# A change to a kernel

A Trainium2 kernel in raw Bass. Each change is traced through the code before it is run; then its result is given, and at the end why.

## The inputs

From the reference program:

~~~python
kernel_name = 'mk_dlrm_tower_d1_rec_r8_702ea5'
~~~

The reference program's inputs, by name, type and shape:

~~~text
r_dense_x: float32 [2048, 128]
ids: int32 [2048, 26]
tbl_0: float32 [1250, 128]
tbl_1: float32 [12500, 128]
tbl_2: float32 [1250, 128]
tbl_3: float32 [125000, 128]
tbl_4: float32 [1250, 128]
tbl_5: float32 [1250, 128]
tbl_6: float32 [1000, 128]
tbl_7: float32 [1000, 128]
tbl_8: float32 [12500, 128]
tbl_9: float32 [1000, 128]
tbl_10: float32 [1000, 128]
tbl_11: float32 [1000, 128]
tbl_12: float32 [1000, 128]
tbl_13: float32 [1250, 128]
tbl_14: float32 [12500, 128]
tbl_15: float32 [1000, 128]
tbl_16: float32 [1000, 128]
tbl_17: float32 [12500, 128]
tbl_18: float32 [12500, 128]
tbl_19: float32 [1000, 128]
tbl_20: float32 [12500, 128]
tbl_21: float32 [1250, 128]
tbl_22: float32 [1000, 128]
tbl_23: float32 [1250, 128]
tbl_24: float32 [1250, 128]
tbl_25: float32 [12500, 128]
W_top1: float32 [479, 512]
b_top1: float32 [512]
W_top2: float32 [512, 256]
b_top2: float32 [256]
W_top3: float32 [256, 1]
~~~

## The kernel

This version passes the check below. Lines that stand in the diff are not repeated here, as marked.

~~~python
from contextlib import ExitStack
import concourse.bass as bass
from concourse import mybir
F32 = mybir.dt.float32
F32R = mybir.dt.float32r
I32 = mybir.dt.int32
I16 = mybir.dt.int16
ALU = mybir.AluOpType
ACT = mybir.ActivationFunctionType
B, D, F = 2048, 128, 26
NF = F + 1
H1, H2 = 512, 256
P = 128
TILE = P
STEP = 2 * TILE
TILES, STEPS = B // TILE, B // STEP
N1, N2 = H1 // P, H2 // P
OH_FIELDS = (6, 7, 9, 10, 11, 12, 15, 16, 19, 22)
OH_ROWS = 1000
NOH = len(OH_FIELDS)
KT = -(-OH_ROWS // P)
KB = 1
UNIT = 2
UNITS = NOH // UNIT
FILLS = KT // KB
BUFS = 12
GATHERED = tuple(f for f in range(F) if f not in OH_FIELDS)
NG = len(GATHERED)
# ... lines 29 to 37 stand in the diff
GBANKS = GROUPS // BANKG
GCOLS = SM * NF
DQ, DB = 4, 3
LAST_D = DQ * DB + 1
LAST_N = NF // DB
# ... lines 43 to 48 stand in the diff
    return min(P, OH_ROWS - P * k)
def tower_kernel(nc, x, ids_g, ids_oh, gathered, oh_tables, w1_pairs, w1_dense, w2, w3, b1, b2, out):
    ctx = ExitStack()
    with ctx:
        sb = lambda name, shape, dt=F32: ctx.enter_context(nc.sbuf_tensor(name, shape, dt))
        ps = lambda name, shape: ctx.enter_context(nc.psum_tensor(name, shape, F32))
        sem = lambda name: ctx.enter_context(nc.semaphore(name))
        ident = sb("ident", [P, P])
        row_i = sb("row_i", [P, KT], I32)
        row_of = sb("row_of", [P, KT])
        tab = sb("tab", [P, NOH, 2, KT, D], F32R)
        w1_sb = sb("w1_sb", [P, DB + 1, H1])
        w2_sb = sb("w2_sb", [P, N1, H2])
        w3_sb = sb("w3_sb", [P, N2])
# ... lines 63 to 87 stand in the diff
        chunk_l = sem("chunk_l")
        gram_zeroed = sem("gram_zeroed")
        onehot_made = sem("onehot_made")
        onehot_used = sem("onehot_used")
        unit_kept = sem("unit_kept")
        quad_turned = sem("quad_turned")
        quad_kept = sem("quad_kept")
        gram_done = sem("gram_done")
        gram_kept = [sem(f"gram_kept{h}") for h in range(2)]
        turn_out = [sem(f"turn_out{u}") for u in range(2)]
# ... lines 98 to 104 stand in the diff
        w3_done = sem("w3_done")
        y_made = sem("y_made")
# ... lines 107 to 113 stand in the diff
        for n in range(NOH):
            for ks in (range(0, KT // 2), range(KT // 2, KT)):
                chunks.append((n, ks))
        NCHUNKS = len(chunks)
        LOADS = [sum(1 for k in ks if chunk_rows(k) < P) + 1 for n, ks in chunks]
        def stage_of(c):
            return stage[:, 512 * (c % NSTAGE):512 * (c % NSTAGE + 1)]
        def chunk_count(c):
            return 16 * sum(LOADS[b] for b in range(c + 1) if b % NSTAGE == c % NSTAGE)
        def chunk_parts(c):
            n, ks = chunks[c]
            at = stage_of(c)
            full = [k for k in ks if chunk_rows(k) == P]
            at = at.rearrange("p (k d) -> p k d", d=D)
            a, b = full[0], full[-1] + 1
            pieces = [(oh_tables[n][P * a:P * b, :].rearrange("(k p) d -> p k d", p=P), at[:, 0:b - a, :],
                       tab[:, n, 0, a:b, :], tab[:, n, 1, a:b, :])]
            for k in ks:
                r = chunk_rows(k)
                if r < P:
                    pieces.append((oh_tables[n][P * k:P * k + r, :], at[0:r, k - a, :],
                                   tab[0:r, n, 0, k, :], tab[0:r, n, 1, k, :]))
            return pieces
        def unit_at(t, o):
            return t * UNITS + o
        def fill_at(t, o, h):
            return (t * UNITS + o) * FILLS + h
        def quad_at(tile, k):
            return tile * NQ + k
        def by_vector(e, a, b, c0, c1):
# ... lines 144 to 168 stand in the diff
            return ps_g[h % 2][0:P, 0:BANKG * GCOLS].rearrange("p (g c) -> p c g", c=GCOLS)
        @block.gpsimd
        def _(pool):
            nc.gpsimd.memset(ident[:], 0.0).then_inc(consts_made, 1)
            nc.gpsimd.iota(row_i[:], pattern=[[P, KT]], base=0, channel_multiplier=1).then_inc(consts_made, 1)
            pool.wait_ge(consts_made, 2)
            nc.gpsimd.affine_select(out=ident[:], in_=ident[:], compare_op=ALU.not_equal, fill=1.0, base=0,
                                    pattern=[[-1, P]], channel_multiplier=1).then_inc(consts_made, 1)
            def gather(tile):
                u = tile % 2
                if tile < 2:
                    pool.wait_ge(idx_in[tile], 16)
                for k, slots in enumerate(QUADS):
# ... lines 182 to 202 stand in the diff
                fs = slice(UNIT * o, UNIT * (o + 1))
                sp.dma_start(ids_b[:, fs, :], ids_oh[t, fs, :].partition_broadcast(P)).then_inc(ids_in[o], 16)
            def load_chunk(c):
                if c >= NSTAGE:
                    sp.wait_ge(chunk_l, c - NSTAGE + 1)
                for src, at, _, _ in chunk_parts(c):
                    sp.dma_start(at, src).then_inc(chunk_in[c % NSTAGE], 16)
            def load_weights():
                sp.dma_start(w1_sb[0:KZ, 0:DB, :], w1_pairs).then_inc(weights_in, 16)
                sp.dma_start(w1_sb[:, DB, :], w1_dense).then_inc(weights_in, 16)
                sp.dma_start(w2_sb[:], w2).then_inc(weights_in, 16)
            def spread(tile):
                u = tile % 2
                for h in range(2):
                    sp.wait_ge(gram_kept[h], GBANKS // 2 * (tile + 1))
                if tile >= 2:
                    sp.wait_ge(z_in[u], Z_DMAS * 16 * (tile // 2))
                for s in range(S4 // 2 if tile == TILES - 1 else S4):
                    for src, to in strip_out(u, s):
                        sp.dma_start(to, src).then_inc(turn_out[u], 16)
# ... lines 223 to 236 stand in the diff
            sp.dma_start(idx[:, 1:, :], ids_g[:, 1:, :]).then_inc(idx_in[1], 16)
# ... lines 238 to 259 stand in the diff
                    load_ids(t + 2, 2)
# ... lines 261 to 267 stand in the diff
                if t + 1 < STEPS:
                    store_y(t - 1)
# ... lines 270 to 277 stand in the diff
                act.wait_ge(chunk_in[c % NSTAGE], chunk_count(c))
                for _, at, hi, _ in chunk_parts(c):
                    last = nc.scalar.copy(hi, at)
                last.then_inc(chunk_h, 1)
            def keep_unit(t, o):
                n = unit_at(t, o)
                act.wait_ge(onehot_used, fill_at(t, o, FILLS - 1) + 1)
                a = NV + UNIT * o
                nc.scalar.copy(by_vector(t % 2, a, a + UNIT, 0, STEP), ps_o[n % 2][:].rearrange("p f b -> p b f")).then_inc(unit_kept, 1)
            def keep_quad(tile, k):
                m = quad_at(tile, k)
                a, b = QUADS[k][0], QUADS[k][-1] + 1
                cols = TILE * (tile % 2)
                act.wait_ge(quad_turned, m + 1)
                nc.scalar.copy(by_vector(tile // 2 % 2, a, b, cols, cols + TILE), ps_t[m % 2][:, 0:b - a, :].rearrange("p f b -> p b f")
                               ).then_inc(quad_kept, 1)
            def keep_gram(tile):
                if tile:
                    act.wait_ge(turn_out[(tile - 1) % 2], TURN_DMAS * 16 * ((tile + 1) // 2))
                for h in range(1, GBANKS, 2):
                    act.wait_ge(gram_done, GBANKS * tile + h + 1)
                    nc.scalar.copy(gram_of(h), products_of(h)).then_inc(gram_kept[h % 2], 1)
            def layer1(t, bank):
                act.wait_ge(w1_done, 2 * t + bank + 1)
                for i in range(2):
# ... lines 303 to 311 stand in the diff
                    act.wait_ge(w3_done, t)
# ... lines 313 to 361 stand in the diff
                keep_unit(t + 1, 1)
# ... lines 363 to 369 stand in the diff
                layer1(t - 1, 1)
                keep_quad(b, 1)
# ... lines 372 to 395 stand in the diff
            act.wait_ge(z_in[1], Z_DMAS * 16 * (STEPS - 1))
# ... lines 397 to 410 stand in the diff
                dve.wait_ge(chunk_h, c + 1)
                for _, at, hi, lo in chunk_parts(c):
                    last = nc.vector.tensor_tensor(lo, at, f32(hi), ALU.subtract)
                last.then_inc(chunk_l, 1)
            def make(t, o, h):
                n = fill_at(t, o, h)
                if h == 0:
                    dve.wait_ge(ids_in[o], 16 * t + 16)
                if n >= BUFS:
                    dve.wait_ge(onehot_used, n - BUFS + 1)
                for i in range(KB):
                    k = KB * h + i
                    r = chunk_rows(k)
                    last = nc.vector.tensor_scalar(onehot[n % BUFS][0:r, i], ids_b[0:r, UNIT * o:UNIT * (o + 1), :],
                                                   row_of[0:r, k:k + 1], None, ALU.is_equal)
                last.then_inc(onehot_made, 1)
            def makes(t, first, end):
                if t < STEPS:
                    for n in range(first, end):
                        make(t, n // FILLS, n % FILLS)
            def keep_gram(tile):
                if tile:
                    dve.wait_ge(turn_out[(tile - 1) % 2], TURN_DMAS * 16 * ((tile + 1) // 2))
                for h in range(0, GBANKS, 2):
                    dve.wait_ge(gram_done, GBANKS * tile + h + 1)
                    nc.vector.tensor_copy(gram_of(h), products_of(h)).then_inc(gram_kept[h % 2], 1)
# ... lines 437 to 457 stand in the diff
            makes(2, 0, BUFS)
            keep_gram(1)
            for t in range(1, STEPS - 1):
                a, b = 2 * t, 2 * t + 1
                makes(t + 1, BUFS, 3 * FILLS + BUFS)
                keep_gram(a)
                makes(t + 1, 3 * FILLS + BUFS, ALL)
                makes(t + 2, 0, BUFS)
                keep_y(t - 1)
                keep_gram(b)
            t, a, b = STEPS - 1, TILES - 2, TILES - 1
# ... lines 469 to 475 stand in the diff
                n = unit_at(t, o)
                if n >= 2:
                    pe.wait_ge(unit_kept, n - 1)
                if t == 0:
                    pe.wait_ge(chunk_l, 2 * UNIT * (o + 1))
                for h in range(FILLS):
                    m = fill_at(t, o, h)
                    pe.wait_ge(onehot_made, m + 1)
                    for i in range(KB):
                        k = KB * h + i
                        r = chunk_rows(k)
                        for j in range(UNIT):
                            for part in range(2):
                                last = nc.tensor.matmul(
                                    ps_o[n % 2][:, j, :], tab[0:r, UNIT * o + j, part, k, :],
                                    onehot[m % BUFS][0:r, i, j, :], start=(k, j, part) == (0, 0, 0),
                                    stop=(k, j, part) == (KT - 1, UNIT - 1, 1), skip_group_check=True)
                    last.then_inc(onehot_used, 1)
            def quad(tile, k):
# ... lines 495 to 511 stand in the diff
                    for g in range(BANKG):
                        b = cols + S4 * (BANKG * h + g)
                        for q in range(S4 // SM):
                            v = emb[t % 2][:, b + SM * q:b + SM * (q + 1), :].rearrange("p b f -> p (b f)")
                            last = nc.tensor.matmul(ps_g[h % 2][HALF_P * q:HALF_P * q + GCOLS, GCOLS * g:GCOLS * (g + 1)],
                                                    v, v, start=True, stop=True)
# ... lines 518 to 530 stand in the diff
                        pe.wait_ge(weights_in, 48)
                elif t:
# ... lines 533 to 602 stand in the diff
                unit(t + 1, 0)
                quad(a, 1)
                unit(t + 1, 1)
# ... lines 606 to 612 stand in the diff
                layer1(t - 1, 1)
                quad(b, 1)
# ... lines 615 to 642 stand in the diff
    from concourse.bass_utils import run_bass_kernel_spmd
    arrays = {name: np.ascontiguousarray(a) for name, a in inputs.items()}
    ids = arrays.pop("ids")
    assert ids.dtype == np.int32 and max(OH_ROWS, 1) < 1 << 15
# ... lines 647 to 652 stand in the diff
    a, b = np.triu_indices(NF, k=1)
    row[a, b] = row[b, a] = np.arange(pairs)
    vec = np.array(SLOT_OF)
    laid = np.zeros((KZ, DB, H1), w1.dtype)
    for blk in range(DB):
        for q in range(DQ):
            i = np.arange(NF)
            laid[q * NF + i, blk] = w1[row[vec[i], vec[(i + DB * q + blk + 1) % NF]]]
        i = LAST_N * blk + np.arange(LAST_N)
        laid[DQ * NF:, blk] = w1[row[vec[i], vec[(i + LAST_D) % NF]]]
    arrays["w1_pairs"] = laid
    arrays["w1_dense"] = np.ascontiguousarray(w1[pairs:])
    arrays["w2"] = np.ascontiguousarray(arrays.pop("W_top2").reshape(N1, P, H2).transpose(1, 0, 2))
    arrays["w3"] = np.ascontiguousarray(arrays.pop("W_top3").reshape(N2, P).T)
    arrays["b1"] = np.ascontiguousarray(arrays.pop("b_top1").reshape(N1, P).T)
    arrays["b2"] = np.ascontiguousarray(arrays.pop("b_top2").reshape(N2, P).T)
    nc = bacc.Bacc("TRN2", target_bir_lowering=False, num_devices=1, dynamic_dma_scratch_size=8192)
# ... lines 670 to 676 stand in the diff
~~~

## The check

Each version is built for the chip and then run in the instruction-level simulator with its race detector on. The run must end, and the outputs must be finite and agree with the reference within bounds. A version can fail by a data race, a semaphore race, a deadlock, NaN or inf, wrong values, a read of memory that it has not written, or a refusal by the build. The simulator fills memory that was never written with NaN and refuses most reads of bytes that still belong to an earlier tile. The race detector takes semaphore waits and drains, with what follows from them, as order. Queue order serves between TensorE's matmuls and transposes, except in the row-tile case below; on another engine it does not order a compute instruction's write after an earlier compute instruction's read, whatever the distance. It also counts as data races, when nothing orders them, two engines on one PSUM bank and 32-partition quadrant, reads included; two matmuls from different row tiles of one tiling mode into one bank and quadrant; and two Pool instructions in which different Q7 cores both read or both write the same 16 partitions, the cores being counted from each operand's start partition. A wait on an engine's compute instruction covers its earlier compute instructions. Most reads of SBUF or PSUM bytes last written under another tensor's name are refused, padding included.

## Change 1, to the kernel above

~~~diff
--- before.py
+++ after.py
@@ -29,9 +29,9 @@
 NV = NG + 1
 SLOT_OF = (F,) + GATHERED + OH_FIELDS
 QF = 4
-QUADS = [range(a, min(NV, a + QF)) for a in range(0, NV, QF)]
+QUADS = [range(a, a + QF) for a in range(1, NV, QF)]
 NQ = len(QUADS)
-assert NOH % UNIT == 0 and KT % KB == 0
+assert NOH % UNIT == 0 and KT % KB == 0 and NG % QF == 0
 S4, SM, HALF_P = 4, 2, 64
 GROUPS = TILE // S4
 BANKG = 8
@@ -43,6 +43,7 @@
 KZ = DQ * NF + LAST_N
 ROW_J = NF + LAST_D
 Z_DMAS = DQ + DB
+WRAP = NF - LAST_D
 TURN_DMAS = 2 * S4
 assert NF * (NF - 1) // 2 == NF * LAST_D and LAST_N * DB == NF and KZ <= P
 def chunk_rows(k):
@@ -63,25 +64,28 @@
         b1_sb = sb("b1_sb", [P, N1])
         b2_sb = sb("b2_sb", [P, N2])
         idx = sb("idx", [P, TILES, NG], I32)
-        rows = [sb(f"rows{u}", [P, NV, D]) for u in range(2)]
+        xs = [sb(f"xs{e}", [P, STEP]) for e in range(2)]
+        rows = [sb(f"rows{u}", [P, NG, D]) for u in range(2)]
         ids_b = sb("ids_b", [P, NOH, STEP], I16)
         onehot = [sb(f"onehot{r}", [P, KB, UNIT, STEP], F32R) for r in range(BUFS)]
         emb = [sb(f"emb{e}", [P, STEP, NF]) for e in range(2)]
         gram = sb("gram", [P, SM, NF, GROUPS])
-        z = sb("z", [P, 2, S4, DB, GROUPS])
+        z = [sb(f"z{e}", [P, 2, S4, DB, GROUPS]) for e in range(2)]
         h1 = sb("h1", [P, N1, STEP])
         h2 = sb("h2", [P, N2, STEP])
-        y_sb = sb("y_sb", [1, STEP])
+        y_sb = sb("y_sb", [HALF_P + 1, TILE])
         turn = [nc.dram_tensor(f"turn{u}", (S4 * NF, ROW_J * GROUPS), F32) for u in range(2)]
         ps_t = [ps(f"ps_t{i}", [P, QF, TILE]) for i in range(2)]
         ps_g = [ps(f"ps_g{i}", [P, 512]) for i in range(2)]
         ps_o = [ps(f"ps_o{i}", [P, UNIT, STEP]) for i in range(2)]
         ps_l = [ps(f"ps_l{i}", [P, 2, STEP]) for i in range(2)]
         consts_made = sem("consts_made")
+        row_made = sem("row_made")
         small_in = sem("small_in")
         idx_in = [sem(f"idx_in{i}") for i in range(2)]
         ids_in = [sem(f"ids_in{o}") for o in range(UNITS)]
         x_in = [sem(f"x_in{u}") for u in range(2)]
+        x_kept = sem("x_kept")
         rows_in = [[sem(f"rows_in{u}_{k}") for k in range(NQ)] for u in range(2)]
         chunk_in = [sem(f"chunk_in{r}") for r in range(13)]
         chunk_h = sem("chunk_h")
@@ -98,7 +102,7 @@
         z_in = [sem(f"z_in{u}") for u in range(2)]
         weights_in = sem("weights_in")
         w1_done = sem("w1_done")
-        w1_last = sem("w1_last")
+        w1_tail = sem("w1_tail")
         h1_made = sem("h1_made")
         w2_done = sem("w2_done")
         h2_made = sem("h2_made")
@@ -107,7 +111,6 @@
         y_out = sem("y_out")
         block = ctx.enter_context(nc.Block())
         f32 = lambda ap: ap.bitcast(F32)
-        x_t = x.rearrange("(t p) d -> t p d", p=TILE)
         stage = emb[1][:].rearrange("p a b -> p (a b)")
         NSTAGE = 13
         chunks = []
@@ -144,25 +147,27 @@
             return emb[e][:, c0:c1, a:b]
         def x_of(t):
             return emb[t % 2][:].rearrange("p (u g s) f -> p u s g f", u=2, s=S4)[:, :, :, :, 0]
-        def by_strip(ap):
-            return ap.rearrange("p (u s g) -> p u s g", s=S4, g=GROUPS)
         def strip_at(s):
             return HALF_P * (s // SM) + NF * (s % SM), s % SM
         def strip_out(u, s):
             p, c = strip_at(s)
             to = turn[u].ap().rearrange("(s i) n -> s i n", s=S4)
             own = gram[p:p + NF, c].rearrange("p j g -> p (j g)")
-            return [(own, to[s, :, 0:NF * GROUPS]), (own[:, 0:LAST_D * GROUPS], to[s, :, NF * GROUPS:])]
-        def z_back(u):
+            wrap = gram[p + WRAP:p + NF, c].rearrange("p j g -> p (j g)")
+            return [(own, to[s, :, 0:NF * GROUPS]), (wrap[:, 0:LAST_D * GROUPS], to[s, WRAP:, NF * GROUPS:])]
+        def z_back(tile):
             row = ROW_J * GROUPS
-            to = z[:, u].rearrange("p s d g -> p s (d g)")
+            u, e = tile % 2, tile // 2 % 2
+            to = z[e][:, u].rearrange("p s d g -> p s (d g)")
             return [(bass.AP(turn[u], (DB * q + 1) * GROUPS, [[row + GROUPS, NF], [NF * row, S4], [1, DB * GROUPS]]),
                      to[NF * q:NF * (q + 1), :, :]) for q in range(DQ)] + [
                     (bass.AP(turn[u], LAST_D * GROUPS + LAST_N * blk * (row + GROUPS),
                              [[row + GROUPS, LAST_N], [NF * row, S4], [1, GROUPS]]),
-                     z[DQ * NF:KZ, u, :, blk, :]) for blk in range(DB)]
-        def last_bank(n):
-            return (ps_o[0], ps_o[1], ps_t[0], ps_t[1])[n][:].rearrange("p a b -> p (a b)")[:, 0:STEP]
+                     z[e][DQ * NF:KZ, u, :, blk, :]) for blk in range(DB)]
+        def tail_chunk(u, n):
+            if u == 0:
+                return ps_o[0][:].rearrange("p a b -> p (a b)")[:, TILE * n:TILE * (n + 1)]
+            return (ps_o[1], ps_t[0])[n // 2][:, n % 2, 0:TILE]
         def gram_of(h):
             return gram[0:P].rearrange("p s j g -> p (s j) g")[:, :, BANKG * h:BANKG * (h + 1)]
         def products_of(h):
@@ -182,21 +187,18 @@
                     if tile >= 2:
                         pool.wait_ge(quad_turned, quad_at(tile - 2, k) + 1)
                     for v in slots:
-                        if SLOT_OF[v] == F:
-                            continue
                         nc.gpsimd.indirect_dma_start(
-                            out=rows[u][:, v, :], out_offset=None, in_=gathered[GATHERED.index(SLOT_OF[v])],
+                            out=rows[u][:, v - 1, :], out_offset=None, in_=gathered[GATHERED.index(SLOT_OF[v])],
                             in_offset=bass.IndirectOffsetOnAxis(ap=idx[:, tile, v - 1:v], axis=0),
                         ).then_inc(rows_in[u][k], 16)
             for tile in range(TILES):
                 gather(tile)
         @block.sync
         def _(sp):
-            def load_x(tile):
-                u = tile % 2
-                if tile >= 2:
-                    sp.wait_ge(quad_turned, quad_at(tile - 2, 0) + 1)
-                sp.dma_start(rows[u][:, 0, :], x_t[tile]).then_inc(x_in[u], 16)
+            def load_x(t):
+                if t >= 2:
+                    sp.wait_ge(w1_done, 2 * (t - 1))
+                sp.dma_start(xs[t % 2][:], x[t]).then_inc(x_in[t % 2], 16)
             def load_ids(t, o):
                 if t:
                     sp.wait_ge(onehot_made, fill_at(t - 1, o, FILLS - 1) + 1)
@@ -223,14 +225,20 @@
             def fetch_z(tile):
                 u = tile % 2
                 t = tile // 2
-                if t:
-                    sp.wait_ge(w1_done, 2 * t)
+                if t >= 2:
+                    sp.wait_ge(w1_done, 2 * (t - 1))
                 sp.wait_ge(turn_out[u], TURN_DMAS * 16 * (tile // 2 + 1))
-                for src, to in z_back(u)[:DQ] if tile == TILES - 1 else z_back(u):
+                for src, to in z_back(tile)[:DQ] if tile == TILES - 1 else z_back(tile):
                     sp.dma_start(to, src).then_inc(z_in[u], 16)
             def store_y(t):
                 sp.wait_ge(y_made, t + 1)
-                sp.dma_start(out.rearrange("b o -> o b")[:, STEP * t:STEP * (t + 1)], y_sb[:]).then_inc(y_out, 16)
+                for u in range(2):
+                    sp.dma_start(out.rearrange("b o -> o b")[:, STEP * t + TILE * u:STEP * t + TILE * (u + 1)],
+                                 y_sb[HALF_P * u:HALF_P * u + 1, :]).then_inc(y_out, 16)
+            def store_tail(u):
+                sp.wait_ge(y_made, STEPS + u)
+                a = STEP * (STEPS - 1) + TILE * u
+                sp.dma_start(out.rearrange("b o -> o b")[:, a:a + TILE], y_sb[HALF_P * u:HALF_P * u + 1, :]).then_inc(y_out, 16)
             sp.dma_start(idx[:, 0, :], ids_g[:, 0, :]).then_inc(idx_in[0], 16)
             for c in range(4):
                 load_chunk(c)
@@ -238,22 +246,17 @@
             load_x(0)
             for c in range(4, NCHUNKS):
                 load_chunk(c)
-                if c == 12:
-                    load_x(1)
+            load_x(1)
             load_weights()
-            load_x(2)
             for o in range(UNITS):
                 load_ids(1, o)
             spread(0)
             fetch_z(0)
-            load_x(3)
             for o in range(UNITS):
                 load_ids(2, o)
             for t in range(1, STEPS):
                 spread(2 * t - 1)
                 fetch_z(2 * t - 1)
-                if t + 1 < STEPS:
-                    load_x(2 * t + 2)
                 if t + 2 < STEPS:
                     load_ids(t + 2, 0)
                     load_ids(t + 2, 1)
@@ -261,7 +264,7 @@
                 spread(2 * t)
                 fetch_z(2 * t)
                 if t + 1 < STEPS:
-                    load_x(2 * t + 3)
+                    load_x(t + 1)
                 if t + 2 < STEPS:
                     load_ids(t + 2, 3)
                     load_ids(t + 2, 4)
@@ -270,8 +273,9 @@
             spread(TILES - 1)
             fetch_z(TILES - 1)
             store_y(STEPS - 2)
-            store_y(STEPS - 1)
-            sp.wait_ge(y_out, 16 * STEPS)
+            store_tail(0)
+            store_tail(1)
+            sp.wait_ge(y_out, 32 * STEPS)
         @block.scalar
         def _(act):
             def chunk(c):
@@ -303,9 +307,6 @@
                     n = 2 * bank + i
                     nc.scalar.activation(h1[:, n, :], ps_l[bank][:, i, :], ACT.Relu, bias=b1_sb[:, n:n + 1]
                                          ).then_inc(h1_made, 1)
-            def last_layer1(n):
-                act.wait_ge(w1_last, n + 1)
-                nc.scalar.activation(h1[:, n, :], last_bank(n), ACT.Relu, bias=b1_sb[:, n:n + 1]).then_inc(h1_made, 1)
             def layer2(t):
                 act.wait_ge(w2_done, t + 1)
                 if t:
@@ -313,49 +314,61 @@
                 for n in range(N2):
                     last = nc.scalar.activation(h2[:, n, :], ps_l[0][:, n, :], ACT.Relu, bias=b2_sb[:, n:n + 1])
                 last.then_inc(h2_made, 1)
+            def tail_layer1(u):
+                for half in range(2):
+                    act.wait_ge(w1_tail, 2 * u + (half if u else 1) + 1)
+                    for n in range(2 * half, 2 * half + 2):
+                        nc.scalar.activation(h1[:, n, TILE * u:TILE * (u + 1)], tail_chunk(u, n), ACT.Relu,
+                                             bias=b1_sb[:, n:n + 1]).then_inc(h1_made, 1)
+            def tail_layer2(u):
+                act.wait_ge(w2_done, STEPS + u)
+                act.wait_ge(w3_done, STEPS - 1 + u)
+                for n in range(N2):
+                    last = nc.scalar.activation(h2[:, n, TILE * u:TILE * (u + 1)], ps_l[0][:, n, TILE * u:TILE * (u + 1)],
+                                                ACT.Relu, bias=b2_sb[:, n:n + 1])
+                last.then_inc(h2_made, 1)
+            def keep_x(t):
+                act.wait_ge(x_in[t % 2], 16 * (t // 2 + 1))
+                nc.scalar.copy(x_of(t), xs[t % 2][:].rearrange("p (u s g) -> p u s g", s=S4, g=GROUPS)).then_inc(x_kept, 1)
             for o in range(UNITS):
                 fs = slice(UNIT * o, UNIT * (o + 1))
                 act.dma_start(ids_b[:, fs, :], ids_oh[0, fs, :].partition_broadcast(P)).then_inc(ids_in[o], 16)
             for dst, src in ((b1_sb, b1), (b2_sb, b2), (w3_sb, w3)):
                 act.dma_start(dst[:], src).then_inc(small_in, 16)
-            act.wait_ge(consts_made, 2)
-            nc.scalar.copy(row_of[:], row_i[:]).then_inc(consts_made, 1)
-            act.wait_ge(small_in, 48)
             def chunks_to(a, b):
                 for c in range(a, b):
                     chunk(c)
-            chunks_to(0, 4)
+            chunks_to(0, 6)
+            keep_x(0)
+            chunks_to(6, 10)
+            keep_unit(0, 0)
             keep_quad(0, 0)
-            chunks_to(4, 6)
-            keep_unit(0, 0)
-            chunks_to(6, 8)
+            chunks_to(10, 14)
+            keep_unit(0, 1)
             keep_quad(0, 1)
-            chunks_to(8, 11)
-            keep_unit(0, 1)
+            chunks_to(14, 17)
             keep_quad(0, 2)
-            chunks_to(11, 15)
             keep_unit(0, 2)
+            chunks_to(17, NCHUNKS)
             keep_quad(0, 3)
-            keep_quad(0, 4)
-            chunks_to(15, 19)
+            keep_unit(0, 3)
             keep_quad(1, 0)
-            keep_unit(0, 3)
-            chunks_to(19, NCHUNKS)
             keep_unit(0, 4)
             keep_gram(0)
             keep_quad(1, 1)
             act.wait_ge(chunk_l, NCHUNKS)
             keep_unit(1, 0)
+            keep_unit(1, 1)
             keep_quad(1, 2)
-            keep_unit(1, 1)
+            keep_unit(1, 2)
             keep_quad(1, 3)
-            keep_unit(1, 2)
-            keep_quad(1, 4)
             keep_unit(1, 3)
             keep_unit(1, 4)
             keep_gram(1)
+            act.wait_ge(small_in, 48)
             for t in range(1, STEPS - 1):
                 a, b = 2 * t, 2 * t + 1
+                keep_x(t)
                 keep_quad(a, 0)
                 keep_unit(t + 1, 0)
                 keep_quad(a, 1)
@@ -363,7 +376,6 @@
                 keep_quad(a, 2)
                 keep_unit(t + 1, 2)
                 keep_quad(a, 3)
-                keep_quad(a, 4)
                 layer1(t - 1, 0)
                 keep_gram(a)
                 keep_quad(b, 0)
@@ -372,24 +384,22 @@
                 keep_unit(t + 1, 3)
                 keep_quad(b, 2)
                 layer2(t - 1)
+                keep_unit(t + 1, 4)
                 keep_quad(b, 3)
-                keep_unit(t + 1, 4)
-                keep_quad(b, 4)
                 keep_gram(b)
             t, a, b = STEPS - 1, TILES - 2, TILES - 1
-            keep_quad(a, 0)
-            keep_quad(a, 1)
-            keep_quad(a, 2)
-            keep_quad(a, 3)
-            keep_quad(a, 4)
+            keep_x(t)
+            for k in range(NQ):
+                keep_quad(a, k)
             keep_gram(a)
+            layer1(t - 1, 0)
+            layer1(t - 1, 1)
             keep_quad(b, 0)
             keep_quad(b, 1)
-            layer1(t - 1, 0)
+            layer2(t - 1)
             keep_quad(b, 2)
-            layer1(t - 1, 1)
+            tail_layer1(0)
             keep_quad(b, 3)
-            keep_quad(b, 4)
             keep_gram(b)
             for h in range(2):
                 act.wait_ge(gram_kept[h], GBANKS // 2 * TILES)
@@ -397,14 +407,13 @@
             for s in range(S4 // 2, S4):
                 for src, to in strip_out(1, s):
                     act.dma_start(to, src).then_inc(turn_out[1], 16)
-            layer2(t - 1)
-            act.wait_ge(w1_done, 2 * t)
+            act.wait_ge(w1_done, 2 * (t - 1))
             act.wait_ge(turn_out[1], TURN_DMAS * 16 * STEPS)
-            for src, to in z_back(1)[DQ:]:
+            for src, to in z_back(TILES - 1)[DQ:]:
                 act.dma_start(to, src).then_inc(z_in[1], 16)
-            for n in range(N1):
-                last_layer1(n)
-            layer2(t)
+            tail_layer2(0)
+            tail_layer1(1)
+            tail_layer2(1)
         @block.vector
         def _(dve):
             def chunk(c):
@@ -437,21 +446,33 @@
             def keep_y(t):
                 dve.wait_ge(w3_done, t + 1)
                 if t:
-                    dve.wait_ge(y_out, 16 * t)
-                nc.vector.tensor_copy(y_sb[:].rearrange("p (u g s) -> p u s g", g=GROUPS, s=S4),
-                                      by_strip(ps_l[1][0:1, 0, :])).then_inc(y_made, 1)
+                    dve.wait_ge(y_out, 32 * t)
+                for u in range(2):
+                    last = by_item(u)
+                last.then_inc(y_made, 1)
+            def by_item(u):
+                p = HALF_P * u
+                return nc.vector.tensor_copy(y_sb[p:p + 1, :].rearrange("p (g s) -> p s g", s=S4),
+                                             ps_l[1][p:p + 1, 0, 0:TILE].rearrange("p (s g) -> p s g", s=S4))
+            def keep_tail(u):
+                dve.wait_ge(w3_done, STEPS + u)
+                if u == 0:
+                    dve.wait_ge(y_out, 32 * (STEPS - 1))
+                by_item(u).then_inc(y_made, 1)
+            dve.wait_ge(consts_made, 2)
+            nc.vector.tensor_copy(row_of[:], row_i[:]).then_inc(row_made, 1)
             for i in range(2):
                 nc.vector.memset(ps_g[i][:], 0.0).then_inc(gram_zeroed, 1)
-            dve.wait_ge(consts_made, 4)
+            dve.wait_ge(row_made, 1)
             per = NCHUNKS // UNITS
             ALL = UNITS * FILLS
-            makes(0, 0, BUFS)
+            makes(0, 0, FILLS)
             for c in range(per):
                 chunk(c)
             for c in range(per, NCHUNKS):
+                n = FILLS // per * c
+                makes(0, n, n + FILLS // per)
                 chunk(c)
-                n = BUFS + FILLS // per * (c - per)
-                makes(0, n, min(ALL, n + FILLS // per))
             makes(1, 0, BUFS)
             keep_gram(0)
             makes(1, BUFS, ALL)
@@ -469,7 +490,8 @@
             keep_gram(a)
             keep_gram(b)
             keep_y(t - 1)
-            keep_y(t)
+            keep_tail(0)
+            keep_tail(1)
         @block.tensor
         def _(pe):
             def unit(t, o):
@@ -495,17 +517,15 @@
                 u, m = tile % 2, quad_at(tile, k)
                 if m >= 2:
                     pe.wait_ge(quad_kept, m - 1)
-                if k == 0:
-                    pe.wait_ge(x_in[u], 16 * (tile // 2 + 1))
-                n = sum(1 for v in QUADS[k] if SLOT_OF[v] != F)
-                pe.wait_ge(rows_in[u][k], 16 * n * (tile // 2 + 1))
+                pe.wait_ge(rows_in[u][k], 16 * QF * (tile // 2 + 1))
                 for i, v in enumerate(QUADS[k]):
-                    last = nc.tensor.transpose(ps_t[m % 2][:, i, :], rows[u][:, v, :], ident[:])
+                    last = nc.tensor.transpose(ps_t[m % 2][:, i, :], rows[u][:, v - 1, :], ident[:])
                 last.then_inc(quad_turned, 1)
             def products(tile):
                 t, cols = tile // 2, TILE * (tile % 2)
                 pe.wait_ge(quad_kept, quad_at(tile, NQ - 1) + 1)
                 pe.wait_ge(unit_kept, unit_at(t, UNITS - 1) + 1)
+                pe.wait_ge(x_kept, t + 1)
                 for h in range(GBANKS):
                     if tile or h >= 2:
                         pe.wait_ge(gram_kept[h % 2], (GBANKS * tile + h) // 2)
@@ -518,13 +538,12 @@
                     last.then_inc(gram_done, 1)
             def w1_part(n, blk):
                 return w1_sb[0:P if blk == DB else KZ, blk, P * n:P * (n + 1)]
-            def z_part(blk, a, b):
-                return z[0:KZ, a:b, :, blk, :].rearrange("p u s g -> p (u s) g")
+            def z_part(t, blk, a, b):
+                return z[t % 2][0:KZ, a:b, :, blk, :].rearrange("p u s g -> p (u s) g")
             def layer1(t, bank):
                 if bank == 0:
                     for u in range(2):
                         pe.wait_ge(z_in[u], Z_DMAS * 16 * (t + 1))
-                    pe.wait_ge(quad_kept, quad_at(2 * t + 1, 0) + 1)
                     if t:
                         pe.wait_ge(h2_made, t)
                     else:
@@ -533,70 +552,78 @@
                     pe.wait_ge(y_made, t)
                 for i in range(2):
                     for blk in range(DB):
-                        nc.tensor.matmul(ps_l[bank][:, i, :], w1_part(2 * bank + i, blk), z_part(blk, 0, 2),
+                        nc.tensor.matmul(ps_l[bank][:, i, :], w1_part(2 * bank + i, blk), z_part(t, blk, 0, 2),
                                          start=blk == 0, stop=False)
-                    last = nc.tensor.matmul(by_strip(ps_l[bank][:, i, :]), w1_part(2 * bank + i, DB), x_of(t),
+                    last = nc.tensor.matmul(ps_l[bank][:, i, :], w1_part(2 * bank + i, DB), xs[t % 2][:],
                                             start=False, stop=True)
                 last.then_inc(w1_done, 1)
-            def last_layer1():
-                t = STEPS - 1
+            def tail_x(u):
                 for n in range(N1):
-                    nc.tensor.matmul(by_strip(last_bank(n)), w1_part(n, DB), x_of(t), start=True, stop=False,
-                                     skip_group_check=True)
-                pe.wait_ge(z_in[0], Z_DMAS * 16 * STEPS)
+                    nc.tensor.matmul(tail_chunk(u, n), w1_part(n, DB), xs[(STEPS - 1) % 2][:, TILE * u:TILE * (u + 1)],
+                                     start=n == 0 or (u, n) == (1, 2), stop=False, skip_group_check=True)
+            def tail_z(u):
+                pe.wait_ge(z_in[u], Z_DMAS * 16 * STEPS)
                 for n in range(N1):
                     for blk in range(DB):
-                        nc.tensor.matmul(last_bank(n)[:, 0:TILE], w1_part(n, blk), z_part(blk, 0, 1),
-                                         start=False, stop=False, skip_group_check=True)
-                pe.wait_ge(z_in[1], Z_DMAS * 16 * STEPS)
-                for n in range(N1):
-                    for blk in range(DB):
-                        last = nc.tensor.matmul(last_bank(n)[:, TILE:STEP], w1_part(n, blk), z_part(blk, 1, 2),
+                        last = nc.tensor.matmul(tail_chunk(u, n), w1_part(n, blk), z_part(STEPS - 1, blk, u, u + 1),
                                                 start=False, stop=blk == DB - 1, skip_group_check=True)
-                    last.then_inc(w1_last, 1)
+                    if n % 2:
+                        last.then_inc(w1_tail, 1)
             def layer2(t):
-                if t == STEPS - 1:
-                    pe.wait_ge(h2_made, t)
                 for c in range(N1):
-                    pe.wait_ge(h1_made, 4 * t + (c + 1 if t == STEPS - 1 else max(c + 1, 2)))
+                    pe.wait_ge(h1_made, N1 * t + max(c + 1, 2))
                     for n in range(N2):
                         last = nc.tensor.matmul(ps_l[0][:, n, :], w2_sb[:, c, P * n:P * (n + 1)], h1[:, c, :],
                                                 start=(c, n) == (0, 0), stop=(c, n) == (N1 - 1, N2 - 1),
                                                 skip_group_check=True)
                 last.then_inc(w2_done, 1)
+            def tail_layer2(u):
+                pe.wait_ge(h2_made, STEPS - 1 + u)
+                cols = slice(TILE * u, TILE * (u + 1))
+                for c in range(N1):
+                    pe.wait_ge(h1_made, N1 * (STEPS - 1 + u) + c + 1)
+                    for n in range(N2):
+                        last = nc.tensor.matmul(ps_l[0][:, n, cols], w2_sb[:, c, P * n:P * (n + 1)], h1[:, c, cols],
+                                                start=(c, n) == (0, 0), stop=(c, n) == (N1 - 1, N2 - 1),
+                                                skip_group_check=True)
+                last.then_inc(w2_done, 1)
+            def outputs(us):
+                for n in range(N2):
+                    for u in us:
+                        last = nc.tensor.matmul(ps_l[1][HALF_P * u:HALF_P * u + 1, 0, 0:TILE], w3_sb[:, n:n + 1],
+                                                h2[:, n, TILE * u:TILE * (u + 1)], start=n == 0, stop=n == N2 - 1,
+                                                skip_group_check=True)
+                last.then_inc(w3_done, 1)
             def layer3(t):
                 pe.wait_ge(h2_made, t + 1)
-                if t == STEPS - 1:
-                    pe.wait_ge(y_made, t)
-                for n in range(N2):
-                    last = nc.tensor.matmul(ps_l[1][0:1, 0, :], w3_sb[:, n:n + 1], h2[:, n, :],
-                                            start=n == 0, stop=n == N2 - 1)
-                last.then_inc(w3_done, 1)
-            pe.wait_ge(consts_made, 4)
+                outputs(range(2))
+            def tail_layer3(u):
+                pe.wait_ge(h2_made, STEPS + u)
+                pe.wait_ge(y_made, STEPS - 1 + u)
+                outputs([u])
+            pe.wait_ge(consts_made, 3)
             pe.wait_ge(gram_zeroed, 2)
-            pe.wait_ge(small_in, 48)
+            unit(0, 0)
             quad(0, 0)
-            unit(0, 0)
+            unit(0, 1)
             quad(0, 1)
-            unit(0, 1)
             quad(0, 2)
             unit(0, 2)
             quad(0, 3)
-            quad(0, 4)
+            unit(0, 3)
             quad(1, 0)
-            unit(0, 3)
             unit(0, 4)
             products(0)
             quad(1, 1)
             unit(1, 0)
+            unit(1, 1)
             quad(1, 2)
-            unit(1, 1)
+            unit(1, 2)
             quad(1, 3)
-            unit(1, 2)
-            quad(1, 4)
             unit(1, 3)
             unit(1, 4)
             products(1)
+            pe.wait_ge(small_in, 48)
             for t in range(1, STEPS - 1):
                 a, b = 2 * t, 2 * t + 1
                 quad(a, 0)
@@ -606,7 +633,6 @@
                 quad(a, 2)
                 unit(t + 1, 2)
                 quad(a, 3)
-                quad(a, 4)
                 layer1(t - 1, 0)
                 products(a)
                 quad(b, 0)
@@ -615,28 +641,31 @@
                 unit(t + 1, 3)
                 quad(b, 2)
                 layer2(t - 1)
+                unit(t + 1, 4)
                 quad(b, 3)
-                unit(t + 1, 4)
-                quad(b, 4)
                 layer3(t - 1)
                 products(b)
             t, a, b = STEPS - 1, TILES - 2, TILES - 1
             for k in range(NQ):
                 quad(a, k)
             products(a)
+            layer1(t - 1, 0)
+            layer1(t - 1, 1)
             quad(b, 0)
             quad(b, 1)
-            layer1(t - 1, 0)
+            layer2(t - 1)
+            tail_x(0)
             quad(b, 2)
-            layer1(t - 1, 1)
+            layer3(t - 1)
+            tail_z(0)
             quad(b, 3)
-            quad(b, 4)
             products(b)
-            layer2(t - 1)
-            layer3(t - 1)
-            last_layer1()
-            layer2(t)
-            layer3(t)
+            tail_x(1)
+            tail_layer2(0)
+            tail_layer3(0)
+            tail_z(1)
+            tail_layer2(1)
+            tail_layer3(1)
 def kernel(**inputs):
     import numpy as np
     import concourse.bacc as bacc
@@ -647,6 +676,8 @@
     low = ids.view(np.int16).reshape(B, F, 2)[:, list(OH_FIELDS), 0]
     arrays["ids_oh"] = np.ascontiguousarray(low.reshape(STEPS, STEP, NOH).transpose(0, 2, 1))
     arrays["ids_g"] = np.ascontiguousarray(ids[:, list(GATHERED)].reshape(TILES, P, NG).transpose(1, 0, 2))
+    x = arrays.pop("r_dense_x").reshape(STEPS, 2, GROUPS, S4, D)
+    arrays["x"] = np.ascontiguousarray(x.transpose(0, 4, 1, 3, 2).reshape(STEPS, D, STEP))
     w1 = arrays.pop("W_top1")
     pairs = NF * (NF - 1) // 2
     row = np.zeros((NF, NF), np.int64)
@@ -670,7 +701,7 @@
     ap = {name: nc.dram_tensor(name, a.shape, mybir.dt.from_np(a.dtype), kind="ExternalInput").ap()
           for name, a in arrays.items()}
     out = nc.dram_tensor("y", (B, 1), F32, kind="ExternalOutput").ap()
-    tower_kernel(nc, ap["r_dense_x"], ap["ids_g"], ap["ids_oh"], [ap[f"tbl_{f}"] for f in GATHERED],
+    tower_kernel(nc, ap["x"], ap["ids_g"], ap["ids_oh"], [ap[f"tbl_{f}"] for f in GATHERED],
                  [ap[f"tbl_{f}"] for f in OH_FIELDS], ap["w1_pairs"], ap["w1_dense"],
                  ap["w2"], ap["w3"], ap["b1"], ap["b2"], out)
     return run_bass_kernel_spmd(nc, [arrays], core_ids=[0]).results[0]["y"]
~~~

### Trace

**Step 1. Inventory.**
- QUADS start at slot 1: `range(1, 17, 4)`, so four full quads and NQ = 4. `WRAP` = 27-13 = 14.
- SBUF: `xs` is new, `rows` has 16 slots, `z` is doubled, `y_sb` is [65,128]. Semaphores `row_made`, `x_kept`, `w1_tail` are new.
- `strip_out` writes wrap columns for rows 14..26 only. `z_back(tile)` picks `z[e]`. `tail_chunk` replaces `last_bank`.
- Pool: gathers go to `v - 1`. SP: `load_x` per step, a looser `fetch_z` wait, `store_y` as two DMAs, `store_tail`.
- ACT: `keep_x`, tail layers, new order, `row_of` moved away, `small_in` wait later.
- DVE: `row_of` copy, `by_item`, `keep_tail`, prologue interleave.
- PE: `xs` as moving operand, halved tail, outputs on partitions 0 and 64, new order.
- Host: `x` laid out as (step, D, u, s, g).

**Step 2. Space.** Bytes per partition: ident 512, row_i and row_of 64, tab 81920, w1 8192, w2 4096, w3/b1/b2 32, idx 1024, xs 2048, rows 16384, ids_b 5120, onehot 24576, emb 55296, gram 6912, z 6144, h1 4096, h2 2048, y 512. The sum is 218976. With 224 KiB active and the 8192 scratch of this build, about 221,000 remain, leaving about 2,000 spare. Rounding of the tiny tensors costs under 100 bytes. PSUM stays at eight banks.

**Step 3. Does z read unwritten DRAM of `turn`?** Row i reads columns i+1..i+12 and i+13. Row 13 reaches 26, which `own` writes. Row 14 reaches 27, and `wrap` begins at row 14. Row 26 reaches 39, the last of 40. Source and destination are both 13 × 416. Every read element is written.

**Step 4. Layout of x.** The host gives columns (u s g) for item u·128+g·4+s. `x_of` views emb's `(u g s)` as u, s, g, so `keep_x` matches. `z_part` and `xs` both carry u, s, g, so the layer 1 sums align. `by_item` turns (s g) into (g s).

**Step 5. `xs` reuse.** `load_x(t)` waits `w1_done >= 2*(t-1)`, which is both banks of layer1(t-2). Is `keep_x(t-2)` covered too? PE products of that step waited `x_kept >= t-1`, so layer1 follows it. PE reads of `xs` have no direct `x_in` wait, but products waited on `x_kept`, and ACT had waited on `x_in`. Load 7 waits 12, after layer1(5), and the SP queue reaches it with z of steps 5 and 6 already requested as far as layer1(5) needs. No cycle results.

**Step 6. emb column 0.** `keep_x(2)` writes emb[0]. ACT's earlier `keep_gram(1)` waited `gram_done >= 8`, the end of products(1). emb[1] is the chunk stage, and `act.wait_ge(chunk_l, NCHUNKS)` precedes `keep_x(1)`. The activation output has three free dimensions on a partition, a legal operand.

**Step 7. z doubled.** fetch_z for step t waits layer1(t-2), which last read `z[t%2]`. Could a later fetch fill an earlier `z_in` count? `spread(tile)` waits `z_in[u] >= 112*(tile//2)` before the next fetch, and ACT does so too (`Z_DMAS * 16 * (STEPS - 1)`) before its part. The final total is 7 DMAs, four on SP and three on ACT. The counts do not mix.

**Step 8. Prologue.** `consts_made` reaches 2 by memset and iota; affine_select adds the third only afterwards. DVE waits 2, copies, then waits `row_made`; PE waits 3 for ident. FILLS = 8, NCHUNKS = 20, per = 4.
- DVE makes 0..7 and does chunks 0..3; then c=4 makes 8,9, c=6 makes 12,13 needing `onehot_used` 1,2. unit(0,0) needs `chunk_l` 4, present.
- c=11 makes 22,23 needing used 12; unit(0,1) needs chunk_l 8 and made 13 by then.
- c=16 needs used 22, in unit(0,2), which needs `unit_kept` 1, chunk_l 12. ACT's keep_unit(0,0) comes after its chunk 9.
- c=19 makes 38,39 needing used 28, in unit(0,3), which needs unit_kept 2 and chunk_l 16. ACT keep_unit(0,1) precedes chunk 14.
- ACT keep_unit(0,2) before chunk 17 needs used 24: made 24 at c=11. quad(0,2) needs quad_kept 1, given earlier.
keep_x(0) needs load_x(0), issued after four chunks. The prologue runs through.

**Step 9. Loop order.** PE and ACT both take unit(t+1,4) before quad(b,3). DVE makes fills 36..39 after keep_gram(a), and products(a) is earlier on PE. At t=1 makes(3,0,12) needs used 120, which is the end of unit(2,4), before layer3(0). Then keep_y(0) and keep_gram(3) follow. ps_t parity is k%2, guarded by `quad_kept >= m-1`.

**Step 10. outputs.** u=0 and u=1 write partitions 0 and 64 of ps_l[1], with one start each. The Trainium skill's PSUM page limits a start's clearing to written quadrants, so the interleaved groups stay independent. Both use a full-row stationary operand, so there is no row-tile clash. DVE reads after `w3_done`; the next bank-1 writer waits `y_made`. y_out: 7·32+2·16 = 256 = 32·8.

**Step 11. Tail banks.** tail_x(0) fills ps_o[0], 4×128 columns, with start at n=0 only; the other chunks find cleared bits and overwrite. Earlier content was kept, since products(a) waited `unit_kept` 40. tail_x(1) uses ps_o[1] and ps_t[0], with starts at n=0 and n=2. quad(b,2) was the last user of ps_t[0], and products(b) waited all quads kept. tail_z adds with start=False and no start in those banks lies between.

ACT reads u=0 only at w1_tail 2, so PE has left the shared bank; u=1 waits 3 and 4 on distinct banks.

**Step 12. Tail counts.** h1_made: 28 after layer1(6), then 29..32 and 33..36, matching `N1*(STEPS-1+u)+c+1`. w2_done 8, 9; h2_made 7 then 8, 9; w3_done 7, 8, 9; y_made 7, 8, 9. All match their waits. tail_layer2(1) clears the bank only after `h2_made >= 8`, when ACT has read it. h1 columns are overwritten after layer2(6), since w1_tail comes later on PE.

**Step 13. Tail deadlock.** tail_z(0) stands before quad(b,3). It needs fetch_z(14), which needs gram of tile 14 and w1_done 12; SP has no earlier wait on tile 15. tail_z(1) needs ACT's DMAs, issued after keep_gram(b) and before `tail_layer2(0)`; products(b) is already ahead of both. keep_y(6) follows keep_gram(b) on DVE, while PE first needs y_made 7 in tail_layer3(0), after products(b). No cycle.

**Step 14. Small constants.** ACT waits `small_in` 48 before its first layer1, PE before its first w3 use. w1 still has `weights_in` 48.

**Step 15. Weighing.** No fault was found. The riskiest new access is the reload of `xs[t%2]`, read by both ACT and PE; `sp.wait_ge(w1_done, 2 * (t - 1))` together with PE's `x_kept` wait closes it. The roughly 2,000 spare bytes leave a small doubt. The forecast is a pass.

Verdict before the run: it passes the check (chance of passing: 86 in 100).

### Result

The version passed the check. It also gave the right result on a Trainium2 chip.

## Why change 1 passed

A near version failed with a semaphore race:

~~~text
SemaphoreRace: DVE (I-1818) waits for semaphore $100 consts_made >= 3, which can be met by DVE (I-1814) (incremented it to 3) and also by Pool (I-55) (incremented it to 4): on hardware the wait may pass after either.
~~~

From that version to this one:

~~~diff
--- before.py
+++ after.py
@@ -81,4 +81,5 @@
         ps_l = [ps(f"ps_l{i}", [P, 2, STEP]) for i in range(2)]
         consts_made = sem("consts_made")
+        row_made = sem("row_made")
         small_in = sem("small_in")
         idx_in = [sem(f"idx_in{i}") for i in range(2)]
@@ -316,5 +317,5 @@
             def tail_layer1(u):
                 for half in range(2):
-                    act.wait_ge(w1_tail, 2 * u + half + 1)
+                    act.wait_ge(w1_tail, 2 * u + (half if u else 1) + 1)
                     for n in range(2 * half, 2 * half + 2):
                         nc.scalar.activation(h1[:, n, TILE * u:TILE * (u + 1)], tail_chunk(u, n), ACT.Relu,
@@ -460,8 +461,8 @@
                 by_item(u).then_inc(y_made, 1)
             dve.wait_ge(consts_made, 2)
-            nc.vector.tensor_copy(row_of[:], row_i[:]).then_inc(consts_made, 1)
+            nc.vector.tensor_copy(row_of[:], row_i[:]).then_inc(row_made, 1)
             for i in range(2):
                 nc.vector.memset(ps_g[i][:], 0.0).then_inc(gram_zeroed, 1)
-            dve.wait_ge(consts_made, 3)
+            dve.wait_ge(row_made, 1)
             per = NCHUNKS // UNITS
             ALL = UNITS * FILLS
@@ -560,5 +561,5 @@
                 for n in range(N1):
                     nc.tensor.matmul(tail_chunk(u, n), w1_part(n, DB), xs[(STEPS - 1) % 2][:, TILE * u:TILE * (u + 1)],
-                                     start=True, stop=False, skip_group_check=True)
+                                     start=n == 0 or (u, n) == (1, 2), stop=False, skip_group_check=True)
             def tail_z(u):
                 pe.wait_ge(z_in[u], Z_DMAS * 16 * STEPS)
@@ -601,5 +602,5 @@
                 pe.wait_ge(y_made, STEPS - 1 + u)
                 outputs([u])
-            pe.wait_ge(consts_made, 4)
+            pe.wait_ge(consts_made, 3)
             pe.wait_ge(gram_zeroed, 2)
             unit(0, 0)
~~~

The start-up handshake could have broken most easily, because the `row_of` copy moves to DVE and DVE must then wait for its own write. On `consts_made`, `memset` and `iota` give 2. Pool's `affine_select` and, in the near version, DVE's copy both start after that 2, and nothing orders one before the other. `dve.wait_ge(consts_made, 3)` could therefore be met by either. The message says so: DVE (I-1814) incremented to 3, Pool (I-55) to 4. If Pool's came first, the wait could pass with `row_of` not yet written.

This version gives the copy its own semaphore. `then_inc(row_made, 1)` followed by `dve.wait_ge(row_made, 1)` has one possible incrementer. `consts_made` is left with Pool's three increments, so PE's `pe.wait_ge(consts_made, 3)` can only mean that `ident` is complete. DVE's first wait of 2 is also unambiguous, since Pool waits for 2 before `affine_select`.

The kernel before the change shared the semaphore too, but DVE and PE waited for 4, the total of all increments. The deciding rule, that a wait must not be satisfiable by different increments, comes from the message. This version passed the check and was right on the chip; the near version on a chip is not run.

The trace in hindsight. The forecast was right. Step 8 carried the decisive facts, "affine_select adds the third only afterwards" and DVE "then waits `row_made`", but never asked whether two engines could meet one wait; step 15 ranked the `xs` reload as riskiest instead. Step 5 names more than it needs in "z of steps 5 and 6 already requested as far as layer1(5) needs": when `load_x(7)` is issued, `fetch_z(12)` has gone but `fetch_z(13)` has not. layer1(5) needs tiles 10 and 11 only, and both are requested, so the step holds. Step 8 is off by one in "made 13": `onehot_used` 12 ends with fill 11, whose wait is `onehot_made` 12. DVE has made 22 fills by then, so the conclusion holds. The space sum of 218976 with about 2,000 spare recounts correctly, and the pass settles that doubt.

To carry over. When an increment moves to another engine and a wait's target drops below the semaphore's full total, list every increment that could supply that value; unless they are ordered, use a separate semaphore.
